# A change to a kernel

A Trainium2 kernel in raw Bass. Each change is traced through the code before it is run; then its result is given, and at the end why.

## The reference

~~~python
import numpy as np
import jax
import jax.numpy as jnp
def _softmax(x, axis=-1):
    return jax.nn.softmax(x, axis=axis)
def _gelu(x):
    return jax.nn.gelu(x, approximate=True)
def _silu(x):
    return jax.nn.silu(x)
def _sigmoid(x):
    return jax.nn.sigmoid(x)
def _layernorm(x, axis=-1, eps=1e-05):
    m = jnp.mean(x, axis=axis, keepdims=True)
    v = jnp.var(x, axis=axis, keepdims=True)
    return (x - m) / jnp.sqrt(v + eps)
def _scatter_add(tgt, idx, src, axis=0):
    return tgt.at[idx].add(src)
def _segment_sum(src, seg, n):
    return jax.ops.segment_sum(src, seg, n)
kernel_name = 'mk_prb_d1_jaxref_r4_610d8c'
def setup_inputs(seed: int=0):
    np.random.seed(seed)
    _w = jnp.asarray
    def _L0_attn_setup():
        import jax, jax.numpy as jnp
        import numpy as np
        B, T, C = (2, 512, 512)
        H, KVH = (16, 4)
        HD = C // H
        REP = H // KVH
        def _alibi_slopes(n_head):
            start = 2.0 ** (-2.0 ** (-(np.log2(n_head) - 3.0)))
            return jnp.asarray([start ** (i + 1) for i in range(n_head)], jnp.float32)
        key = jax.random.key(seed)
        ks = jax.random.split(key, 4)
        sc = 0.02
        return {'x': jax.random.normal(ks[0], (B, T, C), jnp.float32), 'Wq': jax.random.normal(ks[1], (C, C), jnp.float32) * sc, 'Wkv': jax.random.normal(ks[2], (C, HD * KVH * 2), jnp.float32) * sc, 'Wo': jax.random.normal(ks[3], (C, C), jnp.float32) * sc, 'bo': jnp.zeros((C,), jnp.float32)}
    _L0_attn_in = _L0_attn_setup()
    def _L0_ffn_setup():
        import jax, jax.numpy as jnp
        import numpy as np
        BLOCK_SIZE = 32
        HIDDEN_SIZE = 512
        MLP_DIM = 4096
        NVFP4_LUT = jnp.array([0.0, 0.5, 1.0, 1.5, 2.0, 3.0, 4.0, 6.0, 0.0, -0.5, -1.0, -1.5, -2.0, -3.0, -4.0, -6.0], dtype=jnp.float32)
        def dequant_nvfp4(W_packed, scales, block=BLOCK_SIZE):
            N = W_packed.shape[0]
            low = W_packed & 15
            high = W_packed >> 4 & 15
            idx = jnp.stack([low, high], axis=-1).reshape(N, -1)
            vals = NVFP4_LUT[idx]
            K = vals.shape[1]
            vals = vals.reshape(N, K // block, block) * scales[:, :, None]
            return vals.reshape(N, K)
        key = jax.random.key(seed)
        ks = jax.random.split(key, 7)
        x = jax.random.normal(ks[0], (4, 32, HIDDEN_SIZE), dtype=jnp.float32)
        gate_W_packed = jax.random.randint(ks[1], (MLP_DIM, HIDDEN_SIZE // 2), 0, 64, dtype=jnp.int32)
        gate_scales = jax.random.uniform(ks[2], (MLP_DIM, HIDDEN_SIZE // BLOCK_SIZE), dtype=jnp.float32) * 0.1 + 0.001
        up_W_packed = jax.random.randint(ks[3], (MLP_DIM, HIDDEN_SIZE // 2), 0, 64, dtype=jnp.int32)
        up_scales = jax.random.uniform(ks[4], (MLP_DIM, HIDDEN_SIZE // BLOCK_SIZE), dtype=jnp.float32) * 0.1 + 0.001
        down_W_packed = jax.random.randint(ks[5], (HIDDEN_SIZE, MLP_DIM // 2), 0, 64, dtype=jnp.int32)
        down_scales = jax.random.uniform(ks[6], (HIDDEN_SIZE, MLP_DIM // BLOCK_SIZE), dtype=jnp.float32) * 0.1 + 0.001
        return {'x': x, 'gate_W_packed': gate_W_packed, 'gate_scales': gate_scales, 'up_W_packed': up_W_packed, 'up_scales': up_scales, 'down_W_packed': down_W_packed, 'down_scales': down_scales}
    _L0_ffn_in = _L0_ffn_setup()
    _d = {'L0_attn_x': _L0_attn_in['x'], 'L0_attn_Wq': _L0_attn_in['Wq'], 'L0_attn_Wkv': _L0_attn_in['Wkv'], 'L0_attn_Wo': _L0_attn_in['Wo'], 'L0_attn_bo': _L0_attn_in['bo'], 'L0_ffn_gate_W_packed': _L0_ffn_in['gate_W_packed'], 'L0_ffn_gate_scales': _L0_ffn_in['gate_scales'], 'L0_ffn_up_W_packed': _L0_ffn_in['up_W_packed'], 'L0_ffn_up_scales': _L0_ffn_in['up_scales'], 'L0_ffn_down_W_packed': _L0_ffn_in['down_W_packed'], 'L0_ffn_down_scales': _L0_ffn_in['down_scales']}
    _x0 = _d['L0_attn_x']
    _d['L0_attn_x'] = jax.random.normal(jax.random.fold_in(jax.random.key(seed), 1), (1, 2048, 512), dtype=_x0.dtype)
    del _x0
    return _d
def reference(L0_attn_x, L0_attn_Wq, L0_attn_Wkv, L0_attn_Wo, L0_attn_bo, L0_ffn_gate_W_packed, L0_ffn_gate_scales, L0_ffn_up_W_packed, L0_ffn_up_scales, L0_ffn_down_W_packed, L0_ffn_down_scales):
    def _L0_attn_ref(x, Wq, Wkv, Wo, bo):
        import jax, jax.numpy as jnp
        import numpy as np
        B, T, C = (2, 512, 512)
        H, KVH = (16, 4)
        HD = C // H
        REP = H // KVH
        def _alibi_slopes(n_head):
            start = 2.0 ** (-2.0 ** (-(np.log2(n_head) - 3.0)))
            return jnp.asarray([start ** (i + 1) for i in range(n_head)], jnp.float32)
        Bv, Tv, Cv = x.shape
        q = (x @ Wq).reshape(Bv, Tv, H, HD).transpose(0, 2, 1, 3)
        k, v = jnp.split(x @ Wkv, 2, axis=-1)
        k = k.reshape(Bv, Tv, KVH, HD).transpose(0, 2, 1, 3)
        v = v.reshape(Bv, Tv, KVH, HD).transpose(0, 2, 1, 3)
        qg = q.reshape(Bv, REP, KVH, Tv, HD)
        scores = jnp.einsum('brgtd,bgsd->brgts', qg, k) / jnp.sqrt(jnp.float32(HD))
        idx = jnp.arange(Tv)
        diff = (idx[None, :] - idx[:, None]).astype(jnp.float32)
        slopes = _alibi_slopes(H).reshape(REP, KVH)
        bias = jnp.tril(diff)[None, None] * slopes[:, :, None, None]
        causal = idx[None, :] <= idx[:, None]
        scores = jnp.where(causal[None, None, None], scores + bias[None], -jnp.inf)
        attn = jax.nn.softmax(scores, axis=-1)
        out = jnp.einsum('brgts,bgsd->brgtd', attn, v)
        out = out.reshape(Bv, H, Tv, HD).transpose(0, 2, 1, 3).reshape(Bv, Tv, Cv)
        return out @ Wo + bo
    def _L0_ffn_ref(x, gate_W_packed, gate_scales, up_W_packed, up_scales, down_W_packed, down_scales):
        import jax, jax.numpy as jnp
        import numpy as np
        BLOCK_SIZE = 32
        HIDDEN_SIZE = 512
        MLP_DIM = 4096
        NVFP4_LUT = jnp.array([0.0, 0.5, 1.0, 1.5, 2.0, 3.0, 4.0, 6.0, 0.0, -0.5, -1.0, -1.5, -2.0, -3.0, -4.0, -6.0], dtype=jnp.float32)
        def dequant_nvfp4(W_packed, scales, block=BLOCK_SIZE):
            N = W_packed.shape[0]
            low = W_packed & 15
            high = W_packed >> 4 & 15
            idx = jnp.stack([low, high], axis=-1).reshape(N, -1)
            vals = NVFP4_LUT[idx]
            K = vals.shape[1]
            vals = vals.reshape(N, K // block, block) * scales[:, :, None]
            return vals.reshape(N, K)
        B, S, H = x.shape
        xt = x.reshape(B * S, H)
        Wg = dequant_nvfp4(gate_W_packed, gate_scales)
        Wu = dequant_nvfp4(up_W_packed, up_scales)
        Wd = dequant_nvfp4(down_W_packed, down_scales)
        gate = jnp.einsum('th,nh->tn', xt, Wg)
        up = jnp.einsum('th,nh->tn', xt, Wu)
        gelu = jnp.tanh(0.7978845608028654 * (gate + 0.044715 * gate ** 3)) * gate * 0.5 + gate * 0.5
        inter = gelu * up
        out = jnp.einsum('tn,hn->th', inter, Wd)
        return out.reshape(B, S, H)
    x = L0_attn_x
    xn = _layernorm(x, axis=-1)
    x = x + _L0_attn_ref(xn, L0_attn_Wq, L0_attn_Wkv, L0_attn_Wo, L0_attn_bo) + _L0_ffn_ref(xn, L0_ffn_gate_W_packed, L0_ffn_gate_scales, L0_ffn_up_W_packed, L0_ffn_up_scales, L0_ffn_down_W_packed, L0_ffn_down_scales)
    return x
_drawn_inputs = setup_inputs
def setup_inputs(seed=0):
    import zlib
    import numpy as np
    out = dict(_drawn_inputs(seed))
    spreads = {'L0_attn_bo': (0.0, 2.0)}
    factors = {'L0_attn_Wq': 8.0, 'L0_attn_Wkv': 8.0, 'L0_attn_Wo': 8.0}
    for name, (base, spread) in spreads.items():
        noise = np.random.default_rng([zlib.crc32(name.encode()), seed]).standard_normal(out[name].shape)
        drawn = base * np.exp(spread * noise) if base else spread * noise
        out[name] = jnp.asarray(drawn.astype(out[name].dtype))
    for name, factor in factors.items():
        out[name] = (out[name] * factor).astype(out[name].dtype)
    return out
~~~

## The kernel

This version passes the check below. Parts that the changes do not touch are left out, as marked.

~~~python
from contextlib import ExitStack
import numpy as np
import concourse.bass as bass
from concourse import mybir
F32 = mybir.dt.float32
F32R = mybir.dt.float32r
F16 = mybir.dt.float16
BF16 = mybir.dt.bfloat16
I32 = mybir.dt.int32
ALU = mybir.AluOpType
ACT = mybir.ActivationFunctionType
AX = mybir.AxisListType
RMAX = bass.bass_isa.ReduceOp.max
P = 128
T, C = 2048, 512
HEADS, KVH, HD = 16, 4, 32
# ... lines 17 to 20 left out
KT = C // P
CH = 512
NCH = T // CH
TPC = CH // P
NT = T // P
GROUP = 2 * P
NG = MLP // GROUP
WORDS = GROUP * C // 2 // P
SB = WORDS * 2 // BLOCK
assert NG == HEADS
K_FIRST = 3 * 16 * NCH
AUG = 8
NB = 2
XS = 2.0 ** 4
WS = 2.0 ** 8
NIB = 2.0 ** 14
IS = 2.0 ** -10
LIM = 2.0 ** 60
GELU_C = 0.7978845608028654
GELU_A = 0.044715
SLOTS = 48
PV_LAG = 3
def score_blocks():
    out = []
    for c in range(NCH):
        d = TPC * c
        out += [(c, [(j, 0, 0)], CH) for j in range(d + 1)]
        out.append((c, [(d + 1, 0, P), (d + 3, 3 * P, 3 * P)], CH))
        out.append((c, [(d + 2, 0, 2 * P)], 2 * P))
# ... lines 50 to 55 stand in the diff
MAX_END = [sum(m[0] <= c for m in MAXP) for c in range(NCH)]
MAX_PER_SLOT = [2, 2, 2, 2, 1, 2, 1] + [2, 1] * 4 + [2, 1] * 4 + [2, 1, 1]
MAX_AT = [list(range(sum(MAX_PER_SLOT[:s]), sum(MAX_PER_SLOT[:s + 1]))) for s in range(SLOTS)]
assert sum(MAX_PER_SLOT) == NMAX
TURN_MAX_AT = {3: 0, 7: 1, 15: 2, 26: 3}
SCORE_SLOTS = [s for s in range(6, SLOTS) if s - 1 not in TURN_MAX_AT][:NBLK]
SCORE_AT = {s: n for n, s in enumerate(SCORE_SLOTS)}
BLOCKS_BY_TURN = [sum(s <= turn for s in SCORE_SLOTS) for turn in TURN_MAX_AT]
VALUES_AT = {s + PV_LAG: n for s, n in SCORE_AT.items()}
assert max(VALUES_AT) < SLOTS
DECODE_FROM = {26: 0, 31: 1, 36: 2}
DECODE_AT = {s + i: (m, i) for s, m in DECODE_FROM.items() for i in range(5)}
DECODE_FIRST = min(DECODE_FROM)
TURN_W_AT = {31: (0, 0), 32: (0, 1), 36: (1, 0), 37: (1, 1), 41: (2, 0), 42: (2, 1)}
RECIP_AT = {20: 0, 21: 1, 22: 2, 23: 3}
ADD_PARTS_AT, NORMALISE_AT = 22, 25
NORM_STEP = 1
SCALES_AT = {(0, 4): 0, (1, 4): 1, (2, 1): 2}
TABLES_AT = (2, 2)
DECODE_FIRST_AT = {(2, 4): 0, (3, 0): 1, (3, 2): 2}
TURN_FIRST_AT = {(3, 0): 0, (3, 2): 1}
def ffn_pieces():
    out = []
    for w in range(NCH):
        for a in range(2):
            out += [("gate", w, a, 0), ("gate", w, a, 1), ("up", w, a, 0), ("up", w, a, 1)]
            if w:
                out += [("down", w - 1, 2 * a, 0), ("down", w - 1, 2 * a + 1, 0)]
    return out + [("down", NCH - 1, t, 0) for t in range(TPC)]
PIECES = ffn_pieces()
assert len(PIECES) == SLOTS
def build(nc, x, Wq, Wkv, Wo, bo, packed, scales, augq, augk, out):
    x_d = x.rearrange("b t c -> (b t) c")
    out_d = out.rearrange("b t c -> (b t) c")
    q_s = nc.dram_tensor("q_parts", [2, HEADS * HD, T], F32, kind="Internal").ap()
    k_s = nc.dram_tensor("k_parts", [2, KVH * HD, T], F32, kind="Internal").ap()
    v_s = nc.dram_tensor("v_parts", [KVH, P, NT, 2 * HD], F32, kind="Internal").ap()
    aug_s = nc.dram_tensor("aug_rows", [HEADS * AUG, T], F32, kind="Internal").ap()
    o_s = nc.dram_tensor("o_heads", [HEADS + 1, HD, T], F32, kind="Internal").ap()
    with ExitStack() as ctx:
        def sb(name, shape, dt, c=ctx):
            return c.enter_context(nc.sbuf_tensor(name, shape, dt))
        def sem(name):
            return ctx.enter_context(nc.semaphore(name))
# ... lines 100 to 103 left out
        identb = sb("identb", [P, P], BF16)
        mask_ts = sb("mask_ts", [P, P], BF16)
        mask_st = sb("mask_st", [P, P], BF16)
# ... lines 107 to 148 left out
def weight_steps(nc, e, banks):
# ... lines 150 to 185 left out
    def turn_weights(pe, m, a, before, maxima):
# ... lines 187 to 191 left out
        for k in range(KT):
            at = a * C + k * P if m < 2 else k * GROUP + a * P
            mm = nc.tensor.transpose(banks[a][:, k * P:(k + 1) * P], wf[:, at:at + P], ident[:])
        mm.then_inc(wturn_done, 1)
# ... lines 196 to 206 left out
def preamble(nc, e):
    (x_d, Wq, Wkv, scales, augq, augk, q_s, k_s, v_s, aug_s) = (
        e[n] for n in ("x_d", "Wq", "Wkv", "scales", "augq", "augk", "q_s", "k_s", "v_s", "aug_s"))
    xh, xl, acc, ident, identb, mask_ts, mask_st, sc, tab, oscale = (
        e[n] for n in ("xh", "xl", "acc", "ident", "identb", "mask_ts", "mask_st", "sc", "tab", "oscale"))
# ... lines 212 to 214 left out
    with ExitStack() as ctx:
        def sb(name, shape, dt):
            return ctx.enter_context(nc.sbuf_tensor(name, shape, dt))
        def sem(name):
            return ctx.enter_context(nc.semaphore(name))
# ... lines 220 to 235 left out
        def table(*dims):
            size = int(np.prod(dims))
            at = small[:, used[0]:used[0] + size]
            used[0] += size
            return at.rearrange("p (a b) -> p a b", a=dims[0]) if len(dims) == 2 else at
        stats, mv = table(TPC, 6), table(TPC, 2)
        ve, sd, rs, nt_ = (table(TPC) for _ in range(4))
# ... lines 243 to 245 left out
        rmax, rall, rinv = (table(1) for _ in range(3))
        turn = [ctx.enter_context(nc.psum_tensor(f"turn{i}", [P, CH], F32)) for i in range(2)]
        proj = [ctx.enter_context(nc.psum_tensor(f"proj{i}", [P, CH], F32)) for i in range(2)]
        w_ps = [ctx.enter_context(nc.psum_tensor(f"w_ps{i}", [P, CH], F32)) for i in range(2)]
        vps = ctx.enter_context(nc.psum_tensor("vps", [P, CH], F32))
# ... lines 251 to 299 left out
        with nc.Block() as block:
            @block.sync
            def _(sp):
# ... lines 303 to 307 left out
                def first_head(c):
                    cols = slice(c * CH, (c + 1) * CH)
                    wait_stored(sp, NPROJ * c)
                    for part, at in ((0, HD), (0, 2 * HD), (1, 3 * HD)):
                        sp.dma_start(kst[0][at:at + HD, cols].bitcast(F32), k_s[part, 0:HD, cols]).then_inc(k_in[0], 16)
                    wait_stored(sp, NPROJ * c + 1)
                    sp.dma_start(qst[0:AUG, c, :].bitcast(F32), aug_s[0:AUG, cols]).then_inc(q_in[c], 16)
                    for part, at in ((0, HD), (1, 2 * HD), (0, 3 * HD)):
                        sp.dma_start(qst[at:at + HD, c, :].bitcast(F32), q_s[part, 0:HD, cols]).then_inc(q_in[c], 16)
# ... lines 317 to 362 left out
            def _(pool):
                def normalise(c):
                    pool.wait_ge(rs_done, c + 1)
                    for j in range(POOL_TILES, TPC):
                        last = nc.gpsimd.tensor_scalar(xin[c % 2][:, j, :], xin[c % 2][:, j, :], mv[:, j, 0:1],
                                                       rs[:, j:j + 1], ALU.subtract, ALU.mult)
                    last.then_inc(xn_rest, 1)
                nc.gpsimd.memset(ident[:], 0.0).then_inc(pool_step, 1)
                nc.gpsimd.memset(mask_ts[:], 0.0).then_inc(pool_step, 1)
                nc.gpsimd.memset(mask_st[:], 0.0).then_inc(pool_step, 1)
                pool.wait_ge(pool_step, 3)
                nc.gpsimd.affine_select(out=ident[:], in_=ident[:], compare_op=ALU.not_equal, fill=1.0, base=0,
                                        pattern=[[-1, P]], channel_multiplier=1).then_inc(pool_step, 1)
                nc.gpsimd.affine_select(out=mask_ts[:], in_=mask_ts[:], compare_op=ALU.is_ge, fill=-1e30, base=0,
                                        pattern=[[-1, P]], channel_multiplier=1).then_inc(pool_step, 1)
                nc.gpsimd.affine_select(out=mask_st[:], in_=mask_st[:], compare_op=ALU.is_ge, fill=-1e30, base=0,
                                        pattern=[[1, P]], channel_multiplier=-1).then_inc(pool_step, 1)
                pool.wait_ge(pool_step, 6)
                nc.gpsimd.tensor_copy(identb[:], ident[:]).then_inc(ident_done, 1)
# ... lines 382 to 406 left out
            def _(pe):
                def turn_x(c, k):
# ... lines 409 to 415 left out
                    for j in range(TPC):
                        mm = nc.tensor.transpose(turn[n % 2][:, j * P:(j + 1) * P],
                                                 xin[c % 2][:, j, k * P:(k + 1) * P], ident[:])
                    mm.then_inc(turned, 1)
                def project(c, j):
# ... lines 421 to 423 left out
                    for k in range(KT):
                        for q, (wpart, xpart) in enumerate(TERMS):
                            lhs = wkvs[wpart][:, k, 0:KVH * HD] if j == 0 else wq[wpart][:, k, (j - 1) * P:j * P]
                            mm = nc.tensor.matmul(proj[n % 2][:], lhs, xt[xpart][c % 2][:, k, :],
                                                  start=(k == 0 and q == 0), stop=(k == KT - 1 and q == 2))
                    mm.then_inc(projected, 1)
                def project_v(c):
                    if c >= 1:
                        pe.wait_ge(v_lo, c)
                    for k in range(KT):
                        for q, (wpart, xpart) in enumerate(TERMS):
                            mm = nc.tensor.matmul(vps[:], wkvs[wpart][:, k, KVH * HD:], xt[xpart][c % 2][:, k, :],
                                                  start=(k == 0 and q == 0), stop=(k == KT - 1 and q == 2))
                    mm.then_inc(v_sum, 1)
                def turn_v(c):
                    pe.wait_ge(vsum_done, c + 1)
                    for j in range(TPC):
                        mm = nc.tensor.transpose(vps[:, j * P:(j + 1) * P], vsum[:, j * P:(j + 1) * P], ident[:])
                    mm.then_inc(v_turned, 1)
# ... lines 443 to 466 left out
            def _(act):
# ... lines 468 to 517 left out
            def _(dve):
# ... lines 519 to 526 left out
                def statistics(c):
                    xc = xin[c % 2]
                    dve.wait_ge(x_in[c % 2], 16 * (c // 2 + 1))
                    for j in range(TPC):
                        last = nc.vector.bn_stats(stats[:, j, :], xc[:, j, :])
                    link(last)
# ... lines 533 to 536 left out
                    for j in range(TPC):
                        last = nc.vector.bn_aggr(mv[:, j, :], stats[:, j, :])
                    last.then_inc(stats_done, 1)
                def deviations(c):
# ... lines 541 to 544 left out
                    link(nc.vector.tensor_scalar(ve, mv[:, :, 1], EPS, None, ALU.add))
# ... lines 546 to 550 left out
                    link(nc.vector.tensor_scalar(nt_, nt_, -0.5, 1.5, ALU.mult, ALU.add))
                    nc.vector.tensor_tensor(rs, rs, nt_, ALU.mult).then_inc(rs_done, 1)
                    dve.wait_ge(rs_done, c + 1)
                    for j in range(TPC if c < 2 else POOL_TILES):
                        last = nc.vector.tensor_scalar(xc[:, j, :], xc[:, j, :], mv[:, j, 0:1], rs[:, j:j + 1],
                                                       ALU.subtract, ALU.mult)
                    last.then_inc(xn_done, 1)
                def powers(src, dst, idst):
# ... lines 559 to 563 left out
                    link(nc.vector.tensor_scalar(idst.bitcast(I32), dst.bitcast(I32), -1.0, float(254 << 23),
                                                 ALU.mult, ALU.add))
# ... lines 566 to 581 left out
                def scale_tables():
# ... lines 583 to 588 left out
                    link(nc.vector.tensor_scalar(rinv.bitcast(I32), rall.bitcast(I32), -1.0, float(254 << 23),
                                                 ALU.mult, ALU.add))
# ... lines 591 to 642 left out
def main_loop(nc, e):
    q_s, k_s, v_s, aug_s, o_s = (e[n] for n in ("q_s", "k_s", "v_s", "aug_s", "o_s"))
    xh, xl, acc, ident, identb, mask_ts, mask_st, tab, on = (
        e[n] for n in ("xh", "xl", "acc", "ident", "identb", "mask_ts", "mask_st", "tab", "on"))
# ... lines 647 to 651 left out
    with ExitStack() as ctx:
# ... lines 653 to 656 left out
        def sem(name):
            return ctx.enter_context(nc.semaphore(name))
# ... lines 659 to 663 left out
        PR, PP = 3, 4
        p32 = [sb(f"p32_{i}", [P, CH], F32) for i in range(PR)]
        phi = [sb(f"phi{i}", [P, CH], F32R) for i in range(PP)]
        plo = [sb(f"plo{i}", [P, CH], F32R) for i in range(PP)]
        mxp = [sb(f"mxp{i}", [P, TPC, NCH], F32) for i in range(2)]
        mxc = sb("mxc", [P, TPC], F32)
        nmx = sb("nmx", [P, TPC, NB], F32R)
        oraw = [sb(f"oraw{i}", [3 * HD, CH], F32) for i in range(2)]
        gate_ps, up_ps, turn_ps, max_ps, score_ps, o_ps = (
            bank(n) for n in ("gate_ps", "up_ps", "turn_ps", "max_ps", "score_ps", "o_ps"))
        down_ps = [bank(f"down_ps{i}") for i in range(2)]
        pair_ps = (max_ps, turn_ps)
        o_out = [sem(f"o_out{i}") for i in range(2)]
        on_out = sem("on_out")
        recip_done = sem("recip_done")
        identr_done = sem("identr_done")
        o3_ones = sem("o3_ones")
        ones_done = sem("ones_done")
        osum_done = sem("osum_done")
        on_done = sem("on_done")
        gate_done = sem("gate_done")
        up_done = sem("up_done")
        down_done = sem("down_done")
        max_done = sem("max_done")
        maxt_done = sem("maxt_done")
        score_done = sem("score_done")
        pv_done = sem("pv_done")
        square_done = sem("square_done")
        inner_done = sem("inner_done")
        tanh_done = sem("tanh_done")
        gelu_done = sem("gelu_done")
        prod_done = sem("prod_done")
# ... lines 696 to 701 stand in the diff
        oraw_done = sem("oraw_done")
        red_done = sem("red_done")
        mxc_done = sem("mxc_done")
        nhi_done = sem("nhi_done")
        nmx_done = sem("nmx_done")
        acc_done = sem("acc_done")
        load_raw, decode_step, turn_weights, weights_hi, weights_lo = weight_steps(nc, e, pair_ps)
        def loop(eng, body):
            with eng.Fori(0, HEADS // 2) as pair:
                for par in range(2):
                    body(pair * 2 + par, par, pair)
        SEEDED = (gelu_done, prod_done, red_done, brow_done, exp_done, oraw_done, plo_done, il_done,
                  pv_done, down_done, mxc_done, maxt_done, square_done, on_done, on_out, *o_out)
        def after(signals):
            return signals + 1
        def since(base, k, ring):
            return base + max(k - ring + 1, 0)
        GU = 2 * NCH
        ND = NCH * TPC
        with nc.Block() as block:
            @block.sync
            def _(sp):
                def load_k(i, b):
                    for part, at in ((0, HD), (0, 2 * HD), (1, 3 * HD)):
                        sp.dma_start(kst[b][at:at + HD, :].bitcast(F32), k_s[part, bass.ds(i // REP * HD, HD), :]
                                     ).then_inc(k_in[b], 16)
                def load_v(i, b):
                    sp.dma_start(vst[b][:, :, 0:2 * HD].bitcast(F32),
                                 v_s[bass.ds(i // REP, 1)].rearrange("o p t d -> (o p) t d")).then_inc(v_in[b], 16)
                def load_q(i, c):
                    cols = slice(c * CH, (c + 1) * CH)
                    sp.dma_start(qst[0:AUG, c, :].bitcast(F32), aug_s[bass.ds(i * AUG, AUG), cols]).then_inc(q_in[c], 16)
                    for part, at in ((0, HD), (1, 2 * HD), (0, 3 * HD)):
                        sp.dma_start(qst[at:at + HD, c, :].bitcast(F32), q_s[part, bass.ds(i * HD, HD), cols]).then_inc(q_in[c], 16)
# ... lines 736 to 743 left out
                def body(i, par, pair):
                    nxt = (i + 1) % HEADS
                    sp.wait_ge(pv_done, after(i * NBLK))
                    load_k(nxt, 1 - par)
                    load_v(nxt, 1 - par)
                    for c in range(NCH):
                        sp.wait_ge(score_done, i * NBLK + BLK_END[c])
# ... lines 751 to 786 left out
            def _(pe):
                def body(i, par, pair):
                    def mlp(s, half):
                        kind, w, a, part = PIECES[s]
                        if kind == "down":
                            n = w * TPC + a
                            dst = down_ps[n % 2]
                            for q in range(3 * half, 3 * half + 3):
# ... lines 795 to 802 left out
                                mm = nc.tensor.matmul(dst[:], lhs, rhs, start=(q == 0), stop=(q == 5))
                            if half:
                                mm.then_inc(down_done, 1)
# ... lines 806 to 809 left out
                        for q in range(6 * part + 3 * half, 6 * part + 3 * half + 3):
# ... lines 811 to 814 left out
                            rhs = (xh, xh, xl)[term][:, k, w * CH:(w + 1) * CH]
                            mm = nc.tensor.matmul(dst[:], lhs, rhs, start=(q == 0), stop=(q == 11))
                        if part and half:
                            mm.then_inc(gate_done if m == 0 else up_done, 1)
                    def maximum(n):
                        c, t, m = MAXP[n]
                        if t == 0 and m == 0:
                            pe.wait_ge(q_in[c], (i + 1) * 64)
                        pe.wait_ge(red_done, after(since(i * NMAX, n, 2)))
                        dst = pair_ps[n % 2]
                        diag = m == c
                        cols = (t + 1) * P if diag else CH
                        mm = nc.tensor.matmul(dst[:, 0:cols], qst[:, c, t * P:(t + 1) * P],
                                                 kst[par][:, m * CH:m * CH + cols], start=True, stop=True)
                        if diag:
                            mm = nc.tensor.matmul(dst[:, cols - P:cols], identb[:], mask_ts[:], start=False,
                                                     stop=True, skip_group_check=True)
                        mm.then_inc(max_done, 1)
                    def turn_max(c):
                        if c == 0:
                            pe.wait_ge(identr_done, 1)
                        pe.wait_ge(nmx_done, i * NCH + c + 1)
                        pe.wait_ge(exp_done, after(i * NBLK + BLOCKS_BY_TURN[c]))
                        for t in range(TPC):
                            mm = nc.tensor.matmul(score_ps[0:NB, t * P:(t + 1) * P], nmx[:, t, :], identr[:],
                                                  start=True, stop=True)
                        mm.then_inc(maxt_done, 1)
                    def score(n):
                        c, tiles, _ = BLOCKS[n]
# ... lines 844 to 858 stand in the diff
                        if n == 0:
                            pe.wait_ge(ones_done, 2)
                            pe.wait_ge(v_in[par], (pair + 1) * 16)
                        if n == 0 or BLOCKS[n - 1][0] != c:
                            pe.wait_ge(oraw_done, after(i * NCH + c))
                        pe.wait_ge(phi_done, i * NBLK + n + 1)
                        pe.wait_ge(plo_done, after(i * NBLK + n + 1))
                        for src in (phi, plo):
                            for j, col, tok in tiles:
                                width = CH - tok
                                mm = nc.tensor.matmul(
                                    o_ps[0:3 * HD, tok:CH], vst[par][:, j, :], src[n % PP][:, col:col + width],
                                    start=(j == 0 and src is phi), stop=(n == BLK_END[c] - 1 and src is plo),
                                    skip_group_check=True)
                        mm.then_inc(pv_done, 1)
                    pe.wait_ge(k_in[par], pair * 48 + (K_FIRST if par == 0 else 48))
                    pe.wait_ge(wl_done, (i + 1) * 6)
                    for s in range(SLOTS):
                        if s in SCORE_AT:
                            score(SCORE_AT[s])
                        if MAX_AT[s]:
                            maximum(MAX_AT[s][0])
                        mlp(s, 0)
                        if s in VALUES_AT:
                            values(VALUES_AT[s])
                        if len(MAX_AT[s]) > 1:
                            maximum(MAX_AT[s][1])
                        mlp(s, 1)
                        if s in TURN_MAX_AT:
                            turn_max(TURN_MAX_AT[s])
                        if s in TURN_W_AT:
                            m, a = TURN_W_AT[s]
                            turn_weights(pe, m, a, i + 1, (red_done, after((i + 1) * NMAX)))
                loop(pe, body)
            @block.scalar
            def _(act):
                def body(i, par, pair):
                    def square(n):
                        a = n % 2
                        act.wait_ge(gate_done, i * GU + n + 1)
                        act.wait_ge(prod_done, after(since(i * GU, n, 2)))
                        nc.scalar.activation(gl[a][:], gate_ps[:], ACT.Square,
                                             scale=cur[par][:, a:a + 1]).then_inc(square_done, 1)
                    def tanh(n):
                        a = n % 2
                        act.wait_ge(inner_done, i * GU + n + 1)
                        nc.scalar.activation(gl[a][:], gl[a][:], ACT.Tanh,
# ... lines 906 to 912 stand in the diff
                        cols = BLOCKS[n][2]
                        act.wait_ge(exp_done, after(i * NBLK + n + 1))
                        act.wait_ge(pv_done, after(since(i * NBLK, n, PP)))
                        nc.scalar.activation(phi[n % PP][:, 0:cols], p32[n % PR][:, 0:cols], ACT.Copy).then_inc(phi_done, 1)
                    def max_rows(c):
                        act.wait_ge(maxt_done, after(i * NCH + c + 1))
                        nc.scalar.activation(qst[0:NB, c, :], score_ps[0:NB, :], ACT.Copy).then_inc(brow_done, 1)
                    def o_copy(c):
                        act.wait_ge(pv_done, after(i * NBLK + BLK_END[c]))
                        act.wait_ge(o_out[c % 2], after((i * 2 + c // 2) * 48))
                        nc.scalar.activation(oraw[c % 2][:], o_ps[0:3 * HD, :], ACT.Copy).then_inc(oraw_done, 1)
                    act.wait_ge(cur_done, i + 1)
                    for s in range(SLOTS + 2):
                        if s - 1 in TURN_MAX_AT:
                            max_rows(TURN_MAX_AT[s - 1])
                        if 1 <= s <= SLOTS and PIECES[s - 1][0] == "gate" and PIECES[s - 1][3]:
                            square(2 * PIECES[s - 1][1] + PIECES[s - 1][2])
                        if 2 <= s and PIECES[s - 2][0] == "gate" and PIECES[s - 2][3]:
                            tanh(2 * PIECES[s - 2][1] + PIECES[s - 2][2])
                        if s in SCORE_AT:
                            exp(SCORE_AT[s])
                        if s - 1 in TURN_W_AT:
                            m, a = TURN_W_AT[s - 1]
                            if (m, a) == (0, 0):
                                act.wait_ge(down_done, after(i * ND))
                            weights_hi(act, m, a, i + 1, 1 - par)
                        if s in SCORE_AT:
                            prob_hi(SCORE_AT[s])
                        if VALUES_AT.get(s, -1) + 1 in BLK_END:
                            o_copy(BLOCKS[VALUES_AT[s]][0])
                loop(act, body)
            @block.vector
            def _(dve):
                def reciprocals(i, q, b):
                    if q == 0:
                        for o in o_out:
                            dve.wait_ge(o, after(i * NCH // 2 * 48))
                    cols = slice(q * P, (q + 1) * P)
                    nc.vector.reciprocal(o3[b][:, 2, cols], o3[b][:, 2, cols]).then_inc(recip_done, 1)
                def body(i, par, pair):
                    nxt = (i + 1) % HEADS
                    def inner(n):
                        a = n % 2
                        dve.wait_ge(square_done, after(i * GU + n + 1))
                        nc.vector.scalar_tensor_tensor(gl[a][:], gl[a][:], 1.0, gate_ps[:], ALU.add, ALU.mult
                                                       ).then_inc(inner_done, 1)
                    def gelu(n):
                        a = n % 2
                        dve.wait_ge(tanh_done, i * GU + n + 1)
                        nc.vector.scalar_tensor_tensor(gl[a][:], gl[a][:], 1.0, gate_ps[:], ALU.add, ALU.mult
                                                       ).then_inc(gelu_done, 1)
                    def product(n):
                        a = n % 2
                        dve.wait_ge(up_done, i * GU + n + 1)
                        dve.wait_ge(gelu_done, after(i * GU + n + 1))
                        dve.wait_ge(il_done, after(since(i * GU, n, 2)))
                        nc.vector.scalar_tensor_tensor(prod[a][:], gl[a][:], 0.5 * IS / (XS * WS) ** 2, up_ps[:],
                                                       ALU.mult, ALU.mult).then_inc(prod_done, 1)
                    def product_hi(n):
                        w, a = n // 2, n % 2
                        dve.wait_ge(prod_done, after(i * GU + n + 1))
                        if a == 0:
                            dve.wait_ge(down_done, after(i * ND + max(TPC * (w - 1), 0)))
                        nc.vector.tensor_copy(ih[w % 2][:, a, :], prod[a][:]).then_inc(ih_done, 1)
                    def accumulate(n):
                        dve.wait_ge(down_done, after(i * ND + n + 1))
                        if n == 0:
# ... lines 980 to 985 stand in the diff
                        dve.wait_ge(max_done, i * NMAX + n + 1)
                        if t == 0 and m == 0:
                            dve.wait_ge(mxc_done, after(since(i * NCH, c, 2)))
                        nc.vector.tensor_reduce(mxp[c % 2][:, t, m:m + 1], pair_ps[n % 2][:, 0:cols], AX.X, ALU.max
                                                ).then_inc(red_done, 1)
                    def negate_max(c):
                        dve.wait_ge(red_done, after(i * NMAX + MAX_END[c]))
                        nc.vector.tensor_reduce(mxc[:], mxp[c % 2][:, :, 0:c + 1], AX.X, ALU.max).then_inc(mxc_done, 1)
                        dve.wait_ge(mxc_done, after(i * NCH + c + 1))
                        dve.wait_ge(maxt_done, after(i * NCH + c))
                        nc.vector.tensor_scalar(nmx[:, :, 0], mxc[:], -1.0, None, ALU.mult).then_inc(nhi_done, 1)
                        dve.wait_ge(nhi_done, i * NCH + c + 1)
                        nc.vector.scalar_tensor_tensor(nmx[:, :, 1], mxc[:], -1.0, nmx[:, :, 0].bitcast(F32),
                                                       ALU.mult, ALU.subtract).then_inc(nmx_done, 1)
                    for s in range(SLOTS + 2):
                        if s in RECIP_AT:
# ... lines 1002 to 1007 stand in the diff
                            reduce(MAX_AT[s][0])
                        if last[0] == "up" and last[3]:
                            product(n)
                        if last[0] == "gate" and last[3]:
                            inner(n)
                        if s < SLOTS and MAX_AT[s] and MAX_AT[s][0] + 1 in MAX_END:
                            negate_max(MAXP[MAX_AT[s][0]][0])
                        if last[0] == "up" and last[3]:
                            product_hi(n)
                        gate = PIECES[s - 2] if 2 <= s else ("", 0, 0, 0)
                        if gate[0] == "gate" and gate[3]:
                            gelu(2 * gate[1] + gate[2])
                        if s < SLOTS and len(MAX_AT[s]) > 1:
                            reduce(MAX_AT[s][1])
                            if MAX_AT[s][1] + 1 in MAX_END:
                                negate_max(MAXP[MAX_AT[s][1]][0])
                        if s == DECODE_FIRST:
                            dve.wait_ge(gelu_done, after(i * GU))
                            dve.wait_ge(square_done, after(i * GU))
                            dve.wait_ge(wl_done, (i + 1) * 6)
                            nc.vector.tensor_copy(cur[1 - par][:], tab[:, bass.ds(nxt, 1), :].rearrange("p o c -> p (o c)")
                                                  ).then_inc(cur_done, 1)
                        if s in DECODE_AT:
                            decode_step(dve, *DECODE_AT[s], nxt, i + 1)
                        if s - 1 in TURN_W_AT:
                            weights_lo(dve, *TURN_W_AT[s - 1], i + 1, 1 - par)
                loop(dve, body)
                for q in range(4):
                    reciprocals(HEADS, q, 1)
            @block.gpsimd
            def _(pool):
                nc.gpsimd.tensor_scalar(identr[:], ident[:], 1.0, 1.0, ALU.mult, ALU.mult).then_inc(identr_done, 1)
                for b in range(2):
                    nc.gpsimd.memset(vst[b][:, :, 2 * HD:].bitcast(F32), 1.0).then_inc(ones_done, 1)
                nc.gpsimd.memset(o3[1][:], 1.0).then_inc(o3_ones, 1)
                pool.wait_ge(o3_ones, 1)
                nc.gpsimd.memset(acc[:], 0.0).then_inc(acc_done, 1)
                def add_parts(i, b):
                    for o in o_out:
                        pool.wait_ge(o, after(i * NCH // 2 * 48))
                    pool.wait_ge(on_out, after(16 * i))
                    nc.gpsimd.tensor_tensor(on[:], o3[b][:, 0, :], o3[b][:, 1, :], ALU.add).then_inc(osum_done, 1)
                def normalise(i, b):
                    pool.wait_ge(recip_done, 4 * (i + 1))
                    pool.wait_ge(osum_done, i + 1)
                    nc.gpsimd.tensor_tensor(on[:], on[:], o3[b][:, 2, :], ALU.mult).then_inc(on_done, 1)
                def body(i, par, pair):
                    def prob_lo(n):
                        cols = BLOCKS[n][2]
                        pool.wait_ge(phi_done, i * NBLK + n + 1)
                        pool.wait_ge(pv_done, after(since(i * NBLK, n, PP)))
                        nc.gpsimd.tensor_tensor(plo[n % PP][:, 0:cols], p32[n % PR][:, 0:cols],
                                                phi[n % PP][:, 0:cols].bitcast(F32), ALU.subtract).then_inc(plo_done, 1)
                    def product_lo(n):
                        w, a = n // 2, n % 2
                        pool.wait_ge(ih_done, i * GU + n + 1)
                        pool.wait_ge(down_done, after(i * ND + max(TPC * (w - 1), 0)))
                        nc.gpsimd.tensor_tensor(il[w % 2][:, a, :], prod[a][:], ih[w % 2][:, a, :], ALU.subtract
                                                ).then_inc(il_done, 1)
                    for s in range(SLOTS + 1):
                        if s == ADD_PARTS_AT:
                            add_parts(i, 1 - par)
                        if s == NORMALISE_AT:
                            normalise(i, 1 - par)
                        if 1 <= s and PIECES[s - 1][0] == "up" and PIECES[s - 1][3]:
                            product_lo(2 * PIECES[s - 1][1] + PIECES[s - 1][2])
                        if s in SCORE_AT:
                            prob_lo(SCORE_AT[s])
                loop(pool, body)
                add_parts(HEADS, 1)
                normalise(HEADS, 1)
def epilogue(nc, e):
    x_d, out_d, bo, o_s = (e[n] for n in ("x_d", "out_d", "bo", "o_s"))
    acc, ident, oscale, on, wo, wo_in, o_in = (e[n] for n in ("acc", "ident", "oscale", "on", "wo", "wo_in", "o_in"))
    with ExitStack() as ctx:
        def sb(name, shape, dt):
            return ctx.enter_context(nc.sbuf_tensor(name, shape, dt))
        def sem(name):
            return ctx.enter_context(nc.semaphore(name))
        oc = e["oc"] + [sb("oc_last", [P, KVH, CH], F32)]
        woh, wol = (sb(n, [P, KVH, C], F32R) for n in ("woh", "wol"))
        och, ocl = ([sb(f"{n}{i}", [P, KVH, CH], F32R) for i in range(2)] for n in ("och", "ocl"))
        bias = sb("bias", [P, C], F32)
        ones = sb("ones", [P, P], F32)
        diag = sb("diag", [P, KT, P], F32)
        orow = sb("orow", [P, C], F32)
        xr = [sb(f"xr{c}", [P, TPC, C], F32) for c in range(NCH)]
        row_ps = ctx.enter_context(nc.psum_tensor("row_ps", [P, C], F32))
        YB = 6
        y_ps = [ctx.enter_context(nc.psum_tensor(f"y_ps{i}", [P, C], F32)) for i in range(YB)]
        bias_in = sem("bias_in")
        last_in = [sem(f"last_in{c}") for c in range(NCH)]
        x_in2 = [sem(f"x_in2{c}") for c in range(NCH)]
        wo_hi = sem("wo_hi")
        wo_lo = sem("wo_lo")
        oc_hi = sem("oc_hi")
        oc_lo = [sem(f"oc_lo{c}") for c in range(NCH)]
        diag_done = sem("diag_done")
        row_done = sem("row_done")
        orow_done = sem("orow_done")
# ... lines 1108 to 1114 left out
        with nc.Block() as block:
            @block.sync
            def _(sp):
# ... lines 1118 to 1134 left out
            def _(act):
                act.wait_ge(wo_in, 16 * KVH)
                nc.scalar.activation(woh[:], wo, ACT.Copy).then_inc(wo_hi, 1)
                for part, (c, g0, g1) in enumerate(PARTS):
# ... lines 1139 to 1146 left out
            def _(pe):
                def project(n, g):
# ... lines 1149 to 1151 left out
                    for q, (lhs, rhs) in enumerate(terms):
                        mm = nc.tensor.matmul(y_ps[n % YB][:], lhs[c % 2][:, g, cols], rhs[:, g, :],
                                              start=(g == 0 and q == 0), stop=(g == KVH - 1 and q == 2))
                    if g == KVH - 1:
                        mm.then_inc(y_done, 1)
                pe.wait_ge(diag_done, KT + 1)
                for k in range(KT):
                    mm = nc.tensor.matmul(row_ps[:, k * P:(k + 1) * P], ones[:], diag[:, k, :], start=True, stop=True)
                mm.then_inc(row_done, 1)
# ... lines 1161 to 1176 left out
            def _(pool):
                pool.wait_ge(bias_in, 16)
                for c in range(NCH):
# ... lines 1180 to 1182 left out
                    nc.gpsimd.tensor_tensor(xr[c][:], xr[c][:], bias[:].unsqueeze(1).broadcast_to([P, TPC, C]), ALU.add
                                            ).then_inc(xb_done, 1)
            @block.vector
            def _(dve):
                nc.vector.memset(ones[:], 1.0).then_inc(diag_done, 1)
                for k in range(KT):
                    nc.vector.tensor_scalar(diag[:, k, :], ident[:], oscale[:, k:k + 1], None, ALU.mult
# ... lines 1190 to 1197 left out
                for c in range(NCH):
# ... lines 1199 to 1203 left out
                    nc.vector.tensor_tensor(part, part, xr[c][:], ALU.add).then_inc(base_done, 1)
                    dve.wait_ge(base_done, c + 1)
                    for t in range(TPC):
                        n = TPC * c + t
                        dve.wait_ge(y_done, n + 1)
                        nc.vector.tensor_tensor(xr[c][:, t, :], y_ps[n % YB][:], acc[:, n, :], ALU.add
# ... lines 1210 to 1233 left out
def kernel(**inputs):
# ... lines 1235 to 1241 left out
    for name, a in given.items():
# ... lines 1243 to 1250 left out
~~~

## The check

Each version is built for the chip and then run in the instruction-level simulator with its race detector on. The run must end, and the outputs must be finite and agree with the reference within bounds. A version can fail by a data race, a semaphore race, a deadlock, NaN or inf, wrong values, a read of memory that it has not written, or a refusal by the build. The simulator fills memory that was never written with NaN and refuses most reads of bytes that still belong to an earlier tile.

## Change 1, to the kernel above

~~~diff
--- before.py
+++ after.py
@@ -50,6 +50,7 @@
     return out
 BLOCKS = score_blocks()
 NBLK = len(BLOCKS)
+DIAG = [n for n, b in enumerate(BLOCKS) if b[1][0][0] >= TPC * b[0]]
 BLK_END = [sum(b[0] <= c for b in BLOCKS) for c in range(NCH)]
 MAXP = [(c, i, m) for c in range(NCH) for i in range(TPC) for m in range(c + 1)]
 NMAX = len(MAXP)
@@ -696,6 +697,7 @@
         ih_done = sem("ih_done")
         il_done = sem("il_done")
         exp_done = sem("exp_done")
+        masked_done = sem("masked_done")
         phi_done = sem("phi_done")
         plo_done = sem("plo_done")
         brow_done = sem("brow_done")
@@ -844,15 +846,11 @@
                         if n in BLOCKS_BY_TURN:
                             pe.wait_ge(brow_done, after(i * NCH + BLOCKS_BY_TURN.index(n) + 1))
                         pe.wait_ge(exp_done, after(i * NBLK + n))
-                        for at, (j, col, tok) in enumerate(tiles):
+                        for j, col, tok in tiles:
                             width = CH - tok
-                            diag = j >= TPC * c
                             mm = nc.tensor.matmul(score_ps[:, col:col + width], kst[par][:, j * P:(j + 1) * P],
                                                   qst[:, c, tok:CH], start=True, stop=True,
                                                   skip_group_check=True)
-                            if diag:
-                                mm = nc.tensor.matmul(score_ps[:, col:col + P], identb[:], mask_st[:], start=False,
-                                                      stop=True, skip_group_check=True)
                         mm.then_inc(score_done, 1)
                     def values(n):
                         c, tiles, _ = BLOCKS[n]
@@ -906,7 +904,10 @@
                                              scale=cur[par][:, 2 + a:3 + a]).then_inc(tanh_done, 1)
                     def exp(n):
                         cols = BLOCKS[n][2]
-                        act.wait_ge(score_done, i * NBLK + n + 1)
+                        if n in DIAG:
+                            act.wait_ge(masked_done, i * len(DIAG) + DIAG.index(n) + 1)
+                        else:
+                            act.wait_ge(score_done, i * NBLK + n + 1)
                         act.wait_ge(plo_done, after(since(i * NBLK, n, PR)))
                         nc.scalar.activation(p32[n % PR][:, 0:cols], score_ps[:, 0:cols], ACT.Exp).then_inc(exp_done, 1)
                     def prob_hi(n):
@@ -980,6 +981,12 @@
                             dve.wait_ge(acc_done, after(i * ND))
                         nc.vector.tensor_tensor(acc[:, n, :], down_ps[n % 2][:], acc[:, n, :], ALU.add
                                                 ).then_inc(acc_done, 1)
+                    def causal(n):
+                        dve.wait_ge(score_done, i * NBLK + n + 1)
+                        for j, col, tok in BLOCKS[n][1]:
+                            last = nc.vector.tensor_tensor(score_ps[:, col:col + P], score_ps[:, col:col + P],
+                                                           mask_st[:], ALU.add)
+                        last.then_inc(masked_done, 1)
                     def reduce(n):
                         c, t, m = MAXP[n]
                         cols = (t + 1) * P if m == c else CH
@@ -1002,6 +1009,8 @@
                             reciprocals(i, RECIP_AT[s], 1 - par)
                         last = PIECES[s - 1] if 1 <= s <= SLOTS else ("", 0, 0, 0)
                         n = 2 * last[1] + last[2]
+                        if s in SCORE_AT and SCORE_AT[s] in DIAG:
+                            causal(SCORE_AT[s])
                         if last[0] == "down":
                             accumulate(last[1] * TPC + last[2])
                         if s < SLOTS and MAX_AT[s]:
~~~

### Trace

1. The hunks, in order.
 - Hunk 1: new list `DIAG`, the indices of blocks whose first tile has `j >= TPC * c`.
 - Hunk 2: new semaphore `masked_done`.
 - Hunk 3: `score` loses the `identb` x `mask_st` matmul into `score_ps[:, col:col + P]`.
 - Hunk 4: `exp` waits on `masked_done` for blocks in `DIAG`, otherwise on `score_done` as before.
 - Hunk 5: new VectorE function `causal(n)`, which adds `mask_st` in place on `score_ps` and increments `masked_done`.
 - Hunk 6: `causal` is called in VectorE slot `s` after `reciprocals` and before `accumulate`.

2. Contents of `DIAG`. For c=0, d=0, the blocks are n=0 (j=0), n=1 (tiles j=1 and 3) and n=2 (j=2), all diagonal. For c=1, j=0..4 gives n=3..7, of which only n=7 has j=4; n=8 and n=9 follow. For c=2 the diagonal blocks are 18, 19, 20, and for c=3 they are 33, 34, 35. So `len(DIAG)` is 12. Could a block mix diagonal and other tiles, so that the first tile misjudges it? Only the d+1/d+3 block has two tiles, and both satisfy the old per-tile test `j >= TPC * c`. The list matches the removed `diag` flag.

3. Columns and values. The old matmul had `identb` stationary, so it added `mask_st` itself to `col:col + P`. The new line adds the same tile to the same columns: 0:128 for a single tile, 0:128 and 384:512 for the pair. In the pair the first tile has width 384 and the second 128, so the two outputs do not overlap. The fill is -1e30, and Exp of a finite score plus that is 0. Values agree.

4. Operand legality. `nc.vector.tensor_tensor(score_ps[...], score_ps[...], mask_st[:], ALU.add)` has one PSUM input and one SBUF input, and the Trainium skill's PSUM page allows VectorE at most one tensor input from PSUM. `score_ps` is read with F32 activations and written by matmuls; its `bank(n)` helper is left out, but the same helper makes `down_ps`, which `accumulate` adds to fp32 `acc`. A 4-byte PSUM output is legal. `mask_st` is BF16 `[P, P]`, and the engine converts a stream to fp32. Both inputs start at partition 0, so the quadrant hazard does not arise.

5. Who writes the bytes? `mask_st` is filled by the GpSimd `memset` and `affine_select` in the preamble; main_loop unpacks it by name, and its only earlier reader there was TensorE. The writes lie in the preamble's Block, before main_loop's Block. GpSimd's `ident_done` follows `pool.wait_ge(pool_step, 6)`, so the mask is finished before transposes with `ident` can supply the data main_loop needs. The bytes of `score_ps` are written by the score matmul with `start=True, stop=True`, before `score_done`. That matmul writes every column the add touches.

6. Written bits. In the pair block, the second `start=True` clears the bank's bits but not its data. Formerly the mask matmul used `start=False`; nothing accumulates now, so a VectorE write that leaves the bits alone does no harm. The next score starts with `start=True`.

7. Ordering on the `score_ps` bank. `causal(n)` waits `score_done >= i * NBLK + n + 1`. `exp(n)` waits `masked_done >= i * 12 + index + 1`: head 0, n=0 waits for 1; n=18 has index 6 and waits for 7; head 15, n=35 waits for 192. Score n+1 waits `exp_done` for block n, so TensorE cannot write beside the add. `turn_max` waits `exp_done` for `BLOCKS_BY_TURN[c]` blocks. Score slots are 6, 7, 9-15, 17-26, 28-44, so that list is [0, 2, 9, 19], exactly the scores issued before each turn. ScalarE's `max_rows` reads the bank, and scores 0, 2, 9, 19 wait `brow_done`. Every pair is ordered.

8. Two adds with one increment. In the pair block only the second add carries `then_inc`. Could ScalarE read 0:128 before the first lands? The Trainium skill states that VectorE's queue is strict FIFO and that a next op does not start until the pipe empties. It warns that this is no visibility fence for a read by the next op; here the second add reads other columns. The increment comes a whole instruction after the first add.

9. Semaphore bookkeeping. `masked_done` is incremented by VectorE alone, once per diagonal block, and is not in `SEEDED`, matching a wait without `after`. VectorE cannot run ahead, because score n+1 needs `exp(n)`.

10. Deadlock: does TensorE before slot s need VectorE work after `causal` of slot s?
 - Maxima: `maximum(n)` needs `reduce(n-2)`, which lies in an earlier slot.
 - Turns: maxima 3, 11, 23, 39 fall in slots 1, 6, 14, 25, and the turns are in 3, 7, 15, 26, so `nmx_done` comes from an earlier slot. Turn 26 waits for exp of block 18, whose causal is first in VectorE slot 26.
 - MLP: gate 1 ends in slot 1, its `gelu` runs in VectorE slot 3, the next gate is slot 4. Up ends in slot 3, `product` in 4, next up in 6. Down 46 needs the accumulate of VectorE slot 45.

 None closes a loop on those printed dependences.

11. The ScalarE and GpSimd paths. ScalarE slot s runs `square` and `tanh` before `exp`. `tanh` needs `inner` from VectorE slot s-1, while `inner` in VectorE slot s needs the square of ScalarE slot s, issued ahead of exp. GpSimd `product_lo` of slot s needs `product_hi` of VectorE slot s, after causal; exp of block n needs only `plo` of n-3. No cycle appears.

12. Later heads and weights. `reciprocals` in slot 20 precedes causal and waits `o_out` from the previous head, which does not need this head's scores. `turn_weights` in slots 31 and 32 needs decode steps 26-30. ScalarE runs `weights_hi` after exp of its slot, and `weights_lo` is after causal.
 One new coupling: score 20 in slot 29 needs exp of block 19, hence causal in VectorE slot 28, after the decode start in slot 26. Would a raw weight load gated on score 20 close a cycle? The sync lines that issue such loads are left out, so this is undecided; the printed lines show no such gate.

13. Forecast. The riskiest new access is the in-place VectorE add on `score_ps` between TensorE's write and ScalarE's read. `dve.wait_ge(score_done, ...)`, `act.wait_ge(masked_done, ...)` and the existing `exp_done` wait in `score` close it. Values, legality and counts agree, and the residual risk is the unseen sync queue of step 12. The version should pass.

Verdict before the run: it passes the check (chance of passing: 88 in 100).

### Result

The version passed the check.

## Why change 1 passed

A near version produced NaN or inf:

~~~text
NonfiniteError: dt.float32@score_ps_set:[[512, 128], [1, 512]]_acted has 21 nonfinite elements, 0.03204345703125%
~~~

From that version to this one (the hunks that bear on the fault; 4 others are left out):

~~~diff
--- before.py
+++ after.py
@@ -906,13 +905,13 @@
                     def exp(n):
                         cols = BLOCKS[n][2]
-                        act.wait_ge(score_done, i * NBLK + n + 1)
+                        if n in DIAG:
+                            act.wait_ge(masked_done, i * len(DIAG) + DIAG.index(n) + 1)
+                        else:
+                            act.wait_ge(score_done, i * NBLK + n + 1)
                         act.wait_ge(plo_done, after(since(i * NBLK, n, PR)))
                         nc.scalar.activation(p32[n % PR][:, 0:cols], score_ps[:, 0:cols], ACT.Exp).then_inc(exp_done, 1)
                     def prob_hi(n):
                         cols = BLOCKS[n][2]
-                        if n in DIAG:
-                            act.wait_ge(causal_done, i * len(DIAG) + DIAG.index(n) + 1)
-                        else:
-                            act.wait_ge(exp_done, after(i * NBLK + n + 1))
+                        act.wait_ge(exp_done, after(i * NBLK + n + 1))
                         act.wait_ge(pv_done, after(since(i * NBLK, n, PP)))
                         nc.scalar.activation(phi[n % PP][:, 0:cols], p32[n % PR][:, 0:cols], ACT.Copy).then_inc(phi_done, 1)
@@ -983,4 +982,10 @@
                         nc.vector.tensor_tensor(acc[:, n, :], down_ps[n % 2][:], acc[:, n, :], ALU.add
                                                 ).then_inc(acc_done, 1)
+                    def causal(n):
+                        dve.wait_ge(score_done, i * NBLK + n + 1)
+                        for j, col, tok in BLOCKS[n][1]:
+                            last = nc.vector.tensor_tensor(score_ps[:, col:col + P], score_ps[:, col:col + P],
+                                                           mask_st[:], ALU.add)
+                        last.then_inc(masked_done, 1)
                     def reduce(n):
                         c, t, m = MAXP[n]
@@ -1005,4 +1010,6 @@
                         last = PIECES[s - 1] if 1 <= s <= SLOTS else ("", 0, 0, 0)
                         n = 2 * last[1] + last[2]
+                        if s in SCORE_AT and SCORE_AT[s] in DIAG:
+                            causal(SCORE_AT[s])
                         if last[0] == "down":
                             accumulate(last[1] * TPC + last[2])
@@ -1055,12 +1062,4 @@
                     nc.gpsimd.tensor_tensor(on[:], on[:], o3[b][:, 2, :], ALU.mult).then_inc(on_done, 1)
                 def body(i, par, pair):
-                    def causal(n):
-                        c, tiles, _ = BLOCKS[n]
-                        pool.wait_ge(exp_done, after(i * NBLK + n + 1))
-                        for j, col, tok in tiles:
-                            tile = p32[n % PR][:, col:col + P]
-                            last = nc.gpsimd.affine_select(out=tile, in_=tile, compare_op=ALU.is_ge, fill=0.0, base=0,
-                                                           pattern=[[1, P]], channel_multiplier=-1)
-                        last.then_inc(causal_done, 1)
                     def prob_lo(n):
                         cols = BLOCKS[n][2]
~~~

The easiest place to break is the order of mask and `Exp`. `maximum` adds `mask_ts` before the row maximum is taken, so that maximum covers allowed keys only. On a diagonal block a future key's score is therefore not bounded by it, and `Exp` of the difference can overflow. This rule comes from the code.

The passing version masks first. `causal` adds `mask_st`, filled with -1e30, to `score_ps[:, col:col + P]`. `exp` then waits on `act.wait_ge(masked_done, i * len(DIAG) + DIAG.index(n) + 1)`, so future entries give 0.

The near version let `exp` wait on `score_done` and on no mask, applied `ACT.Exp` to unmasked scores, and afterwards replaced the future entries of `p32` with 0.0 through `affine_select`. The message names an activation result of `score_ps` with 21 nonfinite elements; 21 of 128 x 512 is 0.03204%. That stops the run at `Exp`, before the later fill can matter. The overflow is likely +inf: the message does not say inf or NaN, and the lines that build the position rows are left out.

Bank ordering also holds. `causal` waits on `score_done`, `exp` on `masked_done`, and the next `score` on `exp_done`, so TensorE, VectorE and ScalarE take turns on `score_ps`. The add has one PSUM input, which the Trainium skill's PSUM page allows.

The trace in hindsight. One premise of step 8 is too strong: the Vector engine page adds that a next op that is not held starts earlier, and the second add, whose operands start in the same quadrants as the first's, is not held. Queue order and the increment on the second add remain as that step's grounds. Step 3 (masked entries become 0) with step 7 (`score_done`, `masked_done`, `exp_done` in turn) decided it. Recounted: 36 blocks, 12 in `DIAG`, waits 1, 7 and 192, and `BLOCKS_BY_TURN` of [0, 2, 9, 19] all agree. The trace did not say that unmasked future scores could overflow `Exp`, the risk that the near run exposes.

Step 4 inferred the bank's type from a left-out `bank` helper, step 5 relied on partly left-out preamble waits, and step 12 left the raw weight loads undecided. The pass settles for the simulator that these cause no build refusal, uninitialised read or deadlock; it settles nothing about the chip.

To carry over. When a causal mask moves between engines, check that it is applied before `Exp` if the subtracted row maximum covers only allowed keys, and that a wait of `Exp` covers the mask's write, as `masked_done` does here; zeroing afterwards does not prevent an overflow.
